# Start-up reordering: query/key weight split by head pair, new PSUM bank plan for masks, positions and first angles, and moved vector work before the attention loop

A Trainium2 kernel in raw Bass, reviewed for correctness before it was run.

## The reference

~~~python
import numpy as np
import jax
import jax.numpy as jnp
def _softmax(x, axis=-1):
    return jax.nn.softmax(x, axis=axis)
def _gelu(x):
    return jax.nn.gelu(x, approximate=True)
def _silu(x):
    return jax.nn.silu(x)
def _sigmoid(x):
    return jax.nn.sigmoid(x)
def _layernorm(x, axis=-1, eps=1e-05):
    m = jnp.mean(x, axis=axis, keepdims=True)
    v = jnp.var(x, axis=axis, keepdims=True)
    return (x - m) / jnp.sqrt(v + eps)
def _scatter_add(tgt, idx, src, axis=0):
    return tgt.at[idx].add(src)
def _segment_sum(src, seg, n):
    return jax.ops.segment_sum(src, seg, n)
kernel_name = 'mk_adaln_d1_jaxref_r8_506a92'
def setup_inputs(seed: int=0):
    np.random.seed(seed)
    _w = jnp.asarray
    def _L0_attn_setup():
        import jax, jax.numpy as jnp
        import numpy as np
        EMBED = 128
        H = 16
        KV = 4
        D = 64
        K_NODES = 4
        TOP_K = 2
        MAXLEN = 1024
        BASE = 10000.0
        SCALE = D ** (-0.5)
        NEG = -1000000000.0
        def _rotate_half(t):
            h = t.shape[-1] // 2
            return jnp.concatenate([-t[..., h:], t[..., :h]], axis=-1)
        def _rope_cache():
            inv_freq = 1.0 / BASE ** (jnp.arange(0, D, 2, dtype=jnp.float32) / D)
            t = jnp.arange(MAXLEN, dtype=jnp.float32)
            freqs = t[:, None] * inv_freq[None, :]
            emb = jnp.concatenate([freqs, freqs], axis=-1)
            return (jnp.cos(emb), jnp.sin(emb))
        key = jax.random.key(seed)
        ks = jax.random.split(key, 6)
        B, N = (1, 256)
        x = jax.random.normal(ks[0], (B, N, EMBED), jnp.float32)
        wq = 0.02 * jax.random.normal(ks[1], (EMBED, H * D), jnp.float32)
        wk = 0.02 * jax.random.normal(ks[2], (EMBED, KV * D), jnp.float32)
        wv = 0.02 * jax.random.normal(ks[3], (EMBED, KV * D), jnp.float32)
        wr = 0.02 * jax.random.normal(ks[4], (EMBED, H * K_NODES), jnp.float32)
        wo = 0.02 * jax.random.normal(ks[5], (H * D, EMBED), jnp.float32)
        return {'x': x, 'wq': wq, 'wk': wk, 'wv': wv, 'wr': wr, 'wo': wo}
    _L0_attn_in = _L0_attn_setup()
    def _L0_ffn_setup():
        import jax, jax.numpy as jnp
        import numpy as np
        DIM = 128
        HID = 512
        E = 8
        TOPK = 2
        ALPHA = 2.0
        B, T = (1, 256)
        DOWN_SCALE = 0.01
        key = jax.random.key(seed)
        ks = jax.random.split(key, 8)
        s = 1.0 / np.sqrt(DIM)
        sh = 1.0 / np.sqrt(HID)
        return {'x': jax.random.normal(ks[0], (B, T, DIM), jnp.float32), 'w_router': jax.random.uniform(ks[1], (DIM, E), jnp.float32, -s, s), 'w_up': jax.random.uniform(ks[2], (E - 1, DIM, HID), jnp.float32, -s, s), 'w_gate': jax.random.uniform(ks[3], (E - 1, DIM, HID), jnp.float32, -s, s), 'w_down': jax.random.normal(ks[4], (E - 1, HID, DIM), jnp.float32) * DOWN_SCALE, 'ws_up': jax.random.uniform(ks[5], (DIM, HID), jnp.float32, -s, s), 'ws_gate': jax.random.uniform(ks[6], (DIM, HID), jnp.float32, -s, s), 'ws_down': jax.random.normal(ks[7], (HID, DIM), jnp.float32) * DOWN_SCALE}
    _L0_ffn_in = _L0_ffn_setup()
    _L0_c = _w((lambda *s: np.random.randn(*s).astype(np.float32) * 0.05)(4, 128))
    _L0_wmod = _w((lambda *s: np.random.randn(*s).astype(np.float32) * 0.05)(128, 6 * 128) * 128 ** (-0.5))
    _d = {'L0_attn_x': _L0_attn_in['x'], 'L0_attn_wq': _L0_attn_in['wq'], 'L0_attn_wk': _L0_attn_in['wk'], 'L0_attn_wv': _L0_attn_in['wv'], 'L0_attn_wr': _L0_attn_in['wr'], 'L0_attn_wo': _L0_attn_in['wo'], 'L0_ffn_w_router': _L0_ffn_in['w_router'], 'L0_ffn_w_up': _L0_ffn_in['w_up'], 'L0_ffn_w_gate': _L0_ffn_in['w_gate'], 'L0_ffn_w_down': _L0_ffn_in['w_down'], 'L0_ffn_ws_up': _L0_ffn_in['ws_up'], 'L0_ffn_ws_gate': _L0_ffn_in['ws_gate'], 'L0_ffn_ws_down': _L0_ffn_in['ws_down'], 'L0_c': _L0_c, 'L0_wmod': _L0_wmod}
    _x0 = _d['L0_attn_x']
    _d['L0_attn_x'] = jax.random.normal(jax.random.fold_in(jax.random.key(seed), 1), (4, 512, 128), dtype=_x0.dtype)
    del _x0
    return _d
def reference(L0_attn_x, L0_attn_wq, L0_attn_wk, L0_attn_wv, L0_attn_wr, L0_attn_wo, L0_ffn_w_router, L0_ffn_w_up, L0_ffn_w_gate, L0_ffn_w_down, L0_ffn_ws_up, L0_ffn_ws_gate, L0_ffn_ws_down, L0_c, L0_wmod):
    def _L0_attn_ref(x, wq, wk, wv, wr, wo):
        import jax, jax.numpy as jnp
        import numpy as np
        EMBED = 128
        H = 16
        KV = 4
        D = 64
        K_NODES = 4
        TOP_K = 2
        MAXLEN = 1024
        BASE = 10000.0
        SCALE = D ** (-0.5)
        NEG = -1000000000.0
        def _rotate_half(t):
            h = t.shape[-1] // 2
            return jnp.concatenate([-t[..., h:], t[..., :h]], axis=-1)
        def _rope_cache():
            inv_freq = 1.0 / BASE ** (jnp.arange(0, D, 2, dtype=jnp.float32) / D)
            t = jnp.arange(MAXLEN, dtype=jnp.float32)
            freqs = t[:, None] * inv_freq[None, :]
            emb = jnp.concatenate([freqs, freqs], axis=-1)
            return (jnp.cos(emb), jnp.sin(emb))
        B, N, _ = x.shape
        G = H // KV
        q = (x @ wq).reshape(B, N, H, D).transpose(0, 2, 1, 3)
        k = (x @ wk).reshape(B, N, KV, D).transpose(0, 2, 1, 3)
        v = (x @ wv).reshape(B, N, KV, D).transpose(0, 2, 1, 3)
        k = jnp.repeat(k, G, axis=1)
        v = jnp.repeat(v, G, axis=1)
        logits = (x @ wr).reshape(B, N, H, K_NODES).transpose(0, 2, 1, 3)
        tk_vals, tk_idx = jax.lax.top_k(logits, TOP_K)
        tk_w = jax.nn.softmax(tk_vals, axis=-1)
        member = jax.nn.one_hot(tk_idx, K_NODES, dtype=jnp.float32).sum(axis=-2) > 0
        m_i = member.astype(jnp.int32)
        pos = jnp.cumsum(m_i, axis=2) - m_i
        cos_c, sin_c = _rope_cache()
        causal = jnp.tril(jnp.ones((N, N), dtype=bool))
        outs = []
        for n in range(K_NODES):
            p = pos[..., n]
            c = cos_c[p]
            s = sin_c[p]
            qr = q * c + _rotate_half(q) * s
            kr = k * c + _rotate_half(k) * s
            scores = jnp.einsum('bhid,bhjd->bhij', qr, kr) * SCALE
            mk = member[..., n][:, :, None, :]
            scores = jnp.where(causal[None, None] & mk, scores, NEG)
            probs = jax.nn.softmax(scores, axis=-1)
            outs.append(jnp.einsum('bhij,bhjd->bhid', probs, v))
        outs = jnp.stack(outs, axis=3)
        gathered = jnp.take_along_axis(outs, tk_idx[..., None], axis=3)
        y = (tk_w[..., None] * gathered).sum(axis=3)
        y = y.transpose(0, 2, 1, 3).reshape(B, N, H * D)
        return y @ wo
    def _L0_ffn_ref(x, w_router, w_up, w_gate, w_down, ws_up, ws_gate, ws_down):
        import jax, jax.numpy as jnp
        import numpy as np
        DIM = 128
        HID = 512
        E = 8
        TOPK = 2
        ALPHA = 2.0
        B, T = (1, 256)
        DOWN_SCALE = 0.01
        logits = x @ w_router
        probs = jax.nn.softmax(logits.astype(jnp.float32), axis=-1).astype(logits.dtype)
        topk_vals, topk_idx = jax.lax.top_k(probs, TOPK)
        up = jnp.einsum('btd,edh->ebth', x, w_up)
        gate = jax.nn.silu(jnp.einsum('btd,edh->ebth', x, w_gate))
        exp_out = jnp.einsum('ebth,ehd->ebtd', up * gate, w_down)
        out = jnp.zeros_like(x)
        eids = jnp.arange(E - 1)
        for i in range(TOPK - 1):
            idx_i = topk_idx[..., i]
            sel = (idx_i[None, :, :] == eids[:, None, None]).astype(x.dtype)
            gathered = jnp.einsum('ebt,ebtd->btd', sel, exp_out)
            out = out + ALPHA * topk_vals[..., i:i + 1] * gathered
        shared = x @ ws_up * jax.nn.silu(x @ ws_gate) @ ws_down
        return out + shared
    x = L0_attn_x
    mod = (_silu(L0_c) @ L0_wmod).reshape(L0_c.shape[0], 6, 1, -1)
    sa, ca, ga, sb, cb, gb = (mod[:, 0], mod[:, 1], mod[:, 2], mod[:, 3], mod[:, 4], mod[:, 5])
    ga = (2 * (ga >= 0) - 1) * jnp.maximum(jnp.abs(ga), 0.25)
    gb = (2 * (gb >= 0) - 1) * jnp.maximum(jnp.abs(gb), 0.25)
    h = _layernorm(x, axis=-1) * (1 + ca) + sa
    x = x + ga * _L0_attn_ref(h, L0_attn_wq, L0_attn_wk, L0_attn_wv, L0_attn_wr, L0_attn_wo)
    h = _layernorm(x, axis=-1) * (1 + cb) + sb
    x = x + gb * _L0_ffn_ref(h, L0_ffn_w_router, L0_ffn_w_up, L0_ffn_w_gate, L0_ffn_w_down, L0_ffn_ws_up, L0_ffn_ws_gate, L0_ffn_ws_down)
    return x
_drawn_inputs = setup_inputs
def setup_inputs(seed=0):
    import zlib
    import numpy as np
    out = dict(_drawn_inputs(seed))
    spreads = {}
    factors = {'L0_attn_wq': 8.0,
     'L0_attn_wk': 8.0,
     'L0_attn_wv': 8.0,
     'L0_attn_wr': 8.0,
     'L0_attn_wo': 8.0,
     'L0_ffn_w_router': 8.0,
     'L0_ffn_w_up': 8.0,
     'L0_ffn_w_gate': 8.0,
     'L0_ffn_w_down': 8.0,
     'L0_ffn_ws_up': 5.525,
     'L0_ffn_ws_gate': 5.678,
     'L0_ffn_ws_down': 5.49,
     'L0_c': 4.473,
     'L0_wmod': 4.666}
    for name, (base, spread) in spreads.items():
        noise = np.random.default_rng([zlib.crc32(name.encode()), seed]).standard_normal(out[name].shape)
        drawn = base * np.exp(spread * noise) if base else spread * noise
        out[name] = jnp.asarray(drawn.astype(out[name].dtype))
    for name, factor in factors.items():
        out[name] = (out[name] * factor).astype(out[name].dtype)
    return out
~~~

## The kernel before

This version passed the check below.

Parts that the change does not touch are left out, as marked.

~~~python
from contextlib import ExitStack
import concourse.bass as bass
from concourse import mybir
import numpy as np
F32 = mybir.dt.float32
F16 = mybir.dt.float16
U32 = mybir.dt.uint32
ALU = mybir.AluOpType
ACT = mybir.ActivationFunctionType
AX_X = mybir.AxisListType.X
P = 128
B, T, DIM = 4, 512, 128
H, KV, HD, NODES = 16, 4, 64, 4
TB = T // P
NT = B * TB
NH = B * H
STEPS = NH * TB
HALF = HD // 2
SPAN = 8
PAIRS = H // 2
GROUP = H // KV
E, HID = 8, 512
SORTED = (B * T + (E - 1) * (P - 1)) // P
ROW = DIM + 2
TOKENS = B * T
UNITS, PIECES, PIECE = E, 6, 256
LAST = (B - 1) * TB
BIG = 32768.0
MAGIC = 12582912.0
TURN = 2.0 ** 14
TURN_ALL = float(np.float32(TURN / (2 * np.pi)))
TURN_HIGH = 2607.0
TURN_LOW = float(np.float32(TURN / (2 * np.pi) - TURN_HIGH))
TWO_PI = float(np.float32(2 * np.pi))
EPS = 1e-5
def block_kernel(nc, x, wq, wk, wv, wr, wo, w_router, w_up, w_gate, w_down, ws_up, ws_gate, ws_down,
                 c, wmod, inv_freq, out):
    ctx = ExitStack()
    with ctx:
        def sb(name, shape, dt=F32):
            return ctx.enter_context(nc.sbuf_tensor(name, shape, dt))
        def sem(name):
            return ctx.enter_context(nc.semaphore(name))
        ctx.enter_context(nc.allow_non_contiguous_dma(reason="small transposed loads"))
        psum = ctx.enter_context(nc.psum_tensor("psum", [P, 8, 512], F32))
# ... lines 46 to 83 left out
        NS = NT * H
# ... lines 85 to 92 left out
        RED = int(np.sum(_rotary_frequencies()[0] * (T - 1) >= 3.14))
        COLS = 2 * SPAN
        posT = sb("posT", [P, TOKENS], F16)
        PIECED = 3 * 2 * COLS
# ... lines 97 to 104 left out
        R = [sb(f"R{u}", [P, TB, 2, 3, HD]) for u in range(2)]
# ... lines 106 to 109 left out
        QK = sb("QK", [P, 2, 3, T])
        QK_flat = QK[:, :, :, :].rearrange("p u j t -> p (u j t)")
        mk = sb("mk", [P, B, 3, T], F16)
        RING = 2
# ... lines 114 to 152 left out
        halves_d = nc.dram_tensor("weight_halves", [UNITS, P, 2, 3, HID], F16, kind="Internal").ap()
        xs_d = nc.dram_tensor("sorted_rows", [SORTED * P + TOKENS, ROW], F32, kind="Internal").ap()
        yt_d = nc.dram_tensor("expert_rows", [TOKENS + SORTED * P, DIM], F32, kind="Internal").ap()
        w_sh = R[0][:, :, :, :, :].rearrange("p t e j d -> p (t e j d)").bitcast(F16).rearrange(
            "p (l k n) -> p l k n", l=2, k=3)
        AHEAD, UPS, DNS = 4, 3, 4
# ... lines 159 to 206 left out
        S = {n: sem(n) for n in names}
# ... lines 208 to 263 left out
        def _(sp):
# ... lines 265 to 275 left out
            for dst, src in ((w_v32, wv),
                             (w_o[:, :, :], wo.rearrange("(c p) n -> p c n", p=P)), (w_rt[:, :], w_router)):
                sp.dma_start(dst, src).then_inc(S["loaded"], 16)
            sp.wait_ge(S["zero_set"], 2)
            sp.dma_start(xs_d[0:SORTED * P, :].rearrange("(t p) c -> p t c", p=P), zero_rows[:, :, :]
# ... lines 281 to 283 left out
            def load_piece(i):
                src = piece(i // PIECES, i % PIECES)[0]
                dst = wst[:, :] if i % PIECES < 4 else wst[:, :].rearrange("p (c n) -> p c n", c=2)
                sp.dma_start(dst, src).then_inc(S["w_in"], 16)
            def keep_piece(i):
                sp.wait_ge(S["w_lo"], i + 1)
                sp.dma_start(piece(i // PIECES, i % PIECES)[1], whl[:, :, :]).then_inc(S["w_out"], 16)
            sp.wait_ge(S["mk_ev"], 6)
            sp.wait_ge(S["zeros_done"], 2 * RING + 1)
            for n in range(NH):
# ... lines 294 to 337 left out
        def _(pool):
# ... lines 339 to 370 left out
            pool.affine_select(out=row_of[:, :, :], in_=row_of[:, :, :], compare_op=ALU.not_equal, fill=1.0, base=0,
                               pattern=[[-2 * COLS, 3], [-1, 2 * COLS]], channel_multiplier=1).then_inc(S["ident_done"], 1)
            def split_rows(i, high, low, src):
                pool.tensor_copy(high, src).then_inc(S["hs_hi"], 1)
                pool.wait_ge(S["hs_hi"], i + 1)
                pool.tensor_tensor(low, src, high, ALU.subtract).then_inc(S["hs_lo"], 1)
            pool.wait_ge(S["wr_in"], 32)
            pool.wait_ge(S["loaded"], 16 * 7)
            w_two = w_qk[:, :, :, :].rearrange("p l h c -> p l (h c)")
            split_rows(0, w_two[:, 0, :], w_two[:, 1, :], w_qk32)
            split_rows(1, w_v[:, 0, :], w_v[:, 1, :], w_v32)
            pool.wait_ge(S["h_ready"], 1)
            split_rows(2, halves_of(0)[:, 0, :], halves_of(0)[:, 1, :], hT[:, 0:T])
            pool.wait_ge(S["lg_mm"], 2)
            pool.wait_ge(S["sel_a"], 4)
            for e in range(2):
                if e == 1:
                    pool.wait_ge(S["sel_b"], 1)
                pool.tensor_copy(sel16[:, e, :].rearrange("p (a n) -> p a n", n=NODES), sel[:, :, e, :]
                                 ).then_inc(S["sel_cp"], 1)
            def rotate(n, part):
                u, tiles, h = n % 2, slice(n // H * TB, n // H * TB + TB), n % H
                def over_slot(t_):
                    return t_.unsqueeze(2).to_broadcast([P, TB, HD])
                if part == 0:
                    pool.wait_ge(S["prod_done"], 4 * n + 4)
                    if n >= 2:
                        pool.wait_ge(S["t_done"], TB * (n - 1))
                    for half, op in ((0, ALU.subtract), (1, ALU.add)):
                        def halves(t_, a):
# ... lines 401 to 434 left out
            def split(i):
# ... lines 436 to 438 left out
                pool.tensor_copy(whl[:, 0, :], wst[:, :]).then_inc(S["w_hi"], 1)
                pool.wait_ge(S["w_hi"], i + 1)
                pool.tensor_tensor(whl[:, 1, :], wst[:, :], whl[:, 0, :], ALU.subtract).then_inc(S["w_lo"], 1)
            for k in range(STEPS + 1):
                n, s = k // TB, k % TB
                if s == 1 and 0 <= n - RING < UNITS * PIECES:
                    split(n - RING)
                if s == 3 and 4 <= n < 4 + (B - 1) * TB:
                    b, cols = (n - 4) // TB + 1, slice((n - 4) % TB * P, (n - 4) % TB * P + P)
                    split_rows(n - 1, halves_of(b)[:, 0, cols], halves_of(b)[:, 1, cols], hT[:, b * T:(b + 1) * T][:, cols])
                m, part = (n + 2, s - 2) if s >= 2 else (n + 1, s + 2)
                if m < NH:
                    rotate(m, part)
                if k >= 1:
                    coefficients(k - 1)
            pool.wait_ge(S["acc_done"], STEPS)
            pool.wait_ge(S["t_done"], STEPS)
            pool.tensor_copy(gcol4[:, :, :], mod[:, 5, :].unsqueeze(2).to_broadcast([P, B, P])).then_inc(S["gc_done"], 1)
            for b in range(1, B):
                cols = slice(b * T, (b + 1) * T)
                pool.wait_ge(S["h_ready"], B + b + 1)
                pool.tensor_copy(h2[:, 0, cols], h2T[:, cols]).then_inc(S["h2_copy"], 1)
                pool.wait_ge(S["h2_copy"], b)
                pool.tensor_tensor(h2[:, 1, cols], h2T[:, cols], h2[:, 0, cols], ALU.subtract).then_inc(S["h2_low"], 1)
            pool.wait_ge(S["wo_mm"], 2 * B)
            pool.iota(hrows[:, :, DIM + 1].bitcast(U32), [[P, NT]], base=0, channel_multiplier=1
# ... lines 465 to 469 left out
            for t_ in range(NT):
                pool.wait_ge(S["hr_ev"], t_ // TB + 1)
                pool.indirect_dma_start(xs_d[:, :], bass.IndirectOffsetOnAxis(ap=place_u[:, t_:t_ + 1], axis=0),
                                        hrows[:, t_, :], None).then_inc(S["sent"], 16)
            def up_weights(j):
                e = pool.value_load(ids_u[0:1, j:j + 1], min_val=0, max_val=E - 2)
# ... lines 476 to 479 left out
            def send_row(j):
                pool.wait_ge(S["y_row"], j + 1)
                pool.indirect_dma_start(
                    yt_d[:, :], bass.IndirectOffsetOnAxis(ap=xrows[:, j, DIM + 1:DIM + 2].bitcast(U32), axis=0),
                    yrows[j % 4], None).then_inc(S[f"y_out{j % 4}"], 16)
            pool.wait_ge(S["ud_in"], 16 * (E - 1))
            pool.wait_ge(S["ids_done"], 1)
# ... lines 487 to 495 left out
        def _(act):
            def mask_rows(r):
                for kinds, sign in ((slice(0, 1), 1.0), (slice(1, 3), -1.0)):
                    t_ = mring[:, r, kinds, :]
# ... lines 500 to 505 left out
            act.wait_ge(S["c_in"], 48)
            act.activation(c_e[:, :], c_t[:, :], ACT.Exp, scale=-1.0).then_inc(S["c_exp"], 1)
            act.preload_act_table(ACT.Sqrt)
            act.activation(zero_rows[:, :, :], zero[:, :].unsqueeze(2).to_broadcast([P, SORTED, ROW]), ACT.Copy
# ... lines 510 to 522 left out
            for t_ in range(NT):
                if t_ % TB >= 2:
                    act.activation(xn[:, t_, :], x1[:, t_, :], ACT.Identity, bias=rs[:, 2, t_:t_ + 1],
                                   scale=rs[:, 1, t_:t_ + 1]).then_inc(S["xn_a"], 1)
            act.wait_ge(S["mod_done"], 3)
            for b in range(B):
                modulate(0, b, bank[b][:, :])
            for i in range(2):
                act.wait_ge(S["lg_mm"], i + 1)
                act.activation(lg[:, i * 512:(i + 1) * 512], bank[4 + i][:, :], ACT.Copy).then_inc(S["lg_ev"], 1)
            act.preload_act_table(ACT.Silu)
            act.wait_ge(S["ga_mm"], 1)
            act.activation(garow[:, :, :].rearrange("p b d -> p (b d)"), psM[:, :], ACT.Copy).then_inc(S["ga_ev"], 1)
            def keep_value(g):
                act.wait_ge(S["v_mm"], g + 1)
                act.activation(v_b[:, g % 3, :, :].rearrange("p t d -> p (t d)"), psM[:, 0:TB * HD], ACT.Copy
                               ).then_inc(S["v_ev"], 1)
            keep_value(0)
            def keep_mask(i):
                kind, half = i // 2, i % 2
                act.wait_ge(S["mk_t"], i + 1)
                act.activation(mk[0:HD, half * 2:half * 2 + 2, kind, :],
                               bank16[(0, 1, 2, 3, 6, 0)[i]][0:HD, :].rearrange("p (b t) -> p b t", b=2), ACT.Copy,
                               scale=BIG).then_inc(S["mk_ev"], 1)
            def keep_positions(b):
                act.wait_ge(S["row_mm"], b + 1)
                act.activation(posT[0:PIECED, b * T:(b + 1) * T], bank[(4, 4, 6, 0)[b]][0:PIECED, :], ACT.Copy, scale=1.0 / TURN
                               ).then_inc(S["row_ev"], 1)
            def trigonometry(j):
                sine, cosine = [trig[:, j % 2, i, :, :, :, :].rearrange("p h t s f -> p (h t s f)") for i in range(2)]
                act.wait_ge(S["ang_abs"], TB * (3 * j + 1))
                if j:
                    act.activation(sine, sine, ACT.Sin, scale=-TWO_PI).then_inc(S["trig_done"], 1)
                act.activation(cosine, cosine, ACT.Sin, scale=-TWO_PI, bias=half_pi[:, 0:1]).then_inc(S["trig_done"], 1)
            for i in range(4):
                keep_mask(i)
            keep_positions(0)
            keep_mask(4)
            keep_mask(5)
            for t_ in range(TB):
                act.wait_ge(S["ang_abs"], t_ + 1)
                act.activation(trig[:, 0, 0, :, t_, :, :].rearrange("p h s f -> p h (s f)"),
                               bank[(5, 1, 2, 3)[t_]][:, :].rearrange("p (h c) -> p h c", h=SPAN), ACT.Sin, scale=-TWO_PI
                               ).then_inc(S["trig_done"], 1)
            for b in range(1, B):
                keep_positions(b)
            trigonometry(0)
            act.wait_ge(S["w_step"], 3)
            act.activation(lmax[:, 0, :], lmax[:, 0, :], ACT.Tanh, scale=0.5).then_inc(S["w_tanh"], 1)
            act.wait_ge(S["w_tanh"], 1)
            for e in range(2):
                act.activation(wslot[:, :, e], lmax[:, 0, :], ACT.Identity, scale=0.5 - e, bias=one_half[:, 0:1]
                               ).then_inc(S["w_done"], 1)
            act.preload_act_table(ACT.Exp)
            def keep_qk(i):
                n, tb = i // TB, i % TB
                act.wait_ge(S["t_done"], i + 1)
                if i and copies_of_vector(i - 1):
                    act.wait_ge(S["t_ev"], i)
                act.activation(QK[:, n % 2, :, tb * P:(tb + 1) * P], turn_bank(("t", i))[:, 0:3 * P].rearrange("p (j t) -> p j t", j=3),
                               ACT.Copy, scale=HD ** -0.25).then_inc(S["t_ev"], 1)
            def move_pt(k):
                n, ib = k // TB, k % TB
# ... lines 586 to 591 left out
                act.activation(accT[:, n % 3, 0:w, ib * P:(ib + 1) * P],
                               turn_bank(("pt", k))[:, 0:w * P].rearrange("p (j i) -> p j i", j=w), ACT.Copy).then_inc(S["pt_ev"], 1)
            def exponentials(k):
                w = (k % TB + 1) * P
# ... lines 596 to 612 left out
            def keep_y(p):
                act.wait_ge(S["pv_done"], p + 1)
                if p >= PAIRS:
                    act.wait_ge(S["wo_mm"], p // (PAIRS // 2) - 1)
                act.activation(yT[:, p % PAIRS, :], psM[:, :] if p < NH // 2 - 1 else bank[1][:, :], ACT.Copy
                               ).then_inc(S["y_ev"], 1)
# ... lines 619 to 646 left out
            act.wait_ge(S["h_ready"], B + 1)
            act.activation(h2[:, 0, 0:T], h2T[:, 0:T], ACT.Copy).then_inc(S["h0_copy"], 1)
            modulate(1, 1, bank[5][:, :])
            modulate(1, 2, bank[6][:, :])
            act.wait_ge(S["gb_mm"], 1)
            act.wait_ge(S["x1_done"], 2 * B)
            act.activation(garow[:, :, :].rearrange("p b d -> p (b d)"), bank[5][:, :], ACT.Copy).then_inc(S["gb_ev"], 1)
            deviations(2, LAST, NT)
            act.preload_act_table(ACT.Silu)
# ... lines 656 to 660 left out
            def upper_half(i):
                act.wait_ge(S["hid_done"], i + 1)
                if i >= 2:
                    act.wait_ge(S["down_mm"], i - 1)
                act.activation(hid16[i % 2][:, 0, :], hidden[i % 2], ACT.Copy).then_inc(S["hid_hi"], 1)
            def sorted_high(g):
                w = min(4, SORTED - 4 * g) * P
                act.wait_ge(S["xt_mm"], g + 1)
                act.activation(xsT[:, 0, 4 * g * P:4 * g * P + w], bank[4 + g % 2][:, 0:w], ACT.Copy).then_inc(S["xt_hi"], 1)
            def expert_row(j):
                act.wait_ge(S["down_mm"], 16 + j + 1)
                if j >= 4:
                    act.wait_ge(S[f"y_out{j % 4}"], 16 * (j // 4))
                act.activation(yrows[j % 4], bank[6 + j % 2][:, 0:P], ACT.Copy,
                               scale=xrows[:, j, DIM:DIM + 1]).then_inc(S["y_row"], 1)
            for i in range(16):
                gate(i)
# ... lines 678 to 704 left out
        def _(dve):
# ... lines 706 to 723 left out
            def normalize(turn, t0, t1):
# ... lines 725 to 740 left out
                for t_ in range(t0, t1):
                    if turn == 0 and t_ % TB >= 2:
                        continue
                    dve.tensor_scalar(xn[:, t_, :], x1[:, t_, :], mv[:, t_, 0:1], rs[:, 1, t_:t_ + 1],
                                      ALU.subtract, ALU.mult).then_inc(S["xn_done"], 1)
            statistics(0, 0, NT)
            variances(0, 0, NT)
# ... lines 748 to 757 left out
            dve.wait_ge(S["mod_sign"], 2)
            dve.tensor_scalar(gmag[:, :, :], gmag[:, :, :], 0.25, None, ALU.max).then_inc(S["mod_mag"], 1)
            dve.wait_ge(S["mod_mag"], 1)
            dve.scalar_tensor_tensor(g_raw, gsign[:, :, :], -1.0, gmag[:, :, :], ALU.add, ALU.mult
# ... lines 762 to 766 left out
            def turn_pieces():
                dve.wait_ge(S["c_in"], 48)
                dve.tensor_copy(f_high16, freq[:, :]).then_inc(S["turn_step"], 1)
                dve.tensor_scalar(g16[:, 0, :], freq[:, :], TURN_ALL, None, ALU.mult).then_inc(S["turn_step"], 1)
                dve.wait_ge(S["ident_done"], 8)
                dve.tensor_reduce(in_piece, row_of, AX_X, ALU.add).then_inc(S["turn_step"], 1)
                dve.tensor_reduce(in_block, row_of.rearrange("p i c -> p c i"), AX_X, ALU.add).then_inc(S["turn_step"], 1)
                dve.wait_ge(S["turn_step"], 2)
                dve.tensor_tensor(f_low, freq[:, :], f_high16, ALU.subtract).then_inc(S["turn_step"], 1)
                dve.scalar_tensor_tensor(g_rest, f_high16, TURN_HIGH, g16[:, 0, :], ALU.mult, ALU.subtract
                                         ).then_inc(S["turn_step"], 1)
# ... lines 778 to 783 left out
                dve.wait_ge(S["turn_step"], 9)
                dve.tensor_tensor(g16[:, 2, :], g_rest, g16[:, 1, :], ALU.subtract).then_inc(S["turn_step"], 1)
                dve.wait_ge(S["turn_step"], 10)
                dve.tensor_scalar(g_first, g16[:, 0, :], in_piece[:, 0:1], None, ALU.mult).then_inc(S["turn_step"], 1)
                dve.tensor_scalar(g_later, g16[:, 1, :], in_piece[:, 1:2], None, ALU.mult).then_inc(S["turn_step"], 1)
                dve.wait_ge(S["turn_step"], 12)
                dve.scalar_tensor_tensor(g_later, g16[:, 2, :], in_piece[:, 2:3], g_later, ALU.mult, ALU.add
# ... lines 791 to 793 left out
                dve.wait_ge(S["turn_step"], 14)
                def table(dst, g, f0, f1, sign):
                    n = f1 - f0
                    dve.scalar_tensor_tensor(dst, in_block.unsqueeze(2).to_broadcast([P, 2 * COLS, n]), sign,
# ... lines 798 to 805 left out
            L = lg.rearrange("p (a n) -> p a n", n=NODES)
            M = member
# ... lines 808 to 818 left out
            for n, (v, op) in enumerate(((1.5, ALU.is_gt), (0.5, ALU.is_gt), (-0.5, ALU.is_gt), (1.5, ALU.is_lt))):
                dve.tensor_scalar(M[:, :, n], sc[:, n, :], v, None, op).then_inc(S["l_mem"], 1)
            dve.wait_ge(S["l_mem"], 4)
            dve.tensor_copy(member16.rearrange("p (a n) -> p a n", n=NODES), M[:, :, :]).then_inc(S["mem16"], 1)
            sA, sB = sel[:, :, 0, :], sel[:, :, 1, :]
            dve.tensor_tensor(sA[:, :, 1], M[:, :, 1], M[:, :, 0], ALU.is_gt).then_inc(S["sel_a"], 1)
            dve.tensor_tensor(sA[:, :, 2], M[:, :, 2], M[:, :, 3], ALU.mult).then_inc(S["sel_a"], 1)
            dve.tensor_copy(sA[:, :, 0:4:3], M[:, :, 0:4:3]).then_inc(S["sel_a"], 1)
            dve.wait_ge(S["sel_a"], 3)
            dve.tensor_scalar(sA[:, :, 3], sA[:, :, 3], 0.0, None, ALU.mult).then_inc(S["sel_a"], 1)
            dve.wait_ge(S["sel_a"], 4)
            dve.tensor_tensor(sB, M[:, :, :], sA, ALU.subtract).then_inc(S["sel_b"], 1)
            dve.wait_ge(S["sel_b"], 1)
            for i in range(2):
                dve.wait_ge(S["pos_mm"], i + 1)
                a0, a1 = i * NS // 2, (i + 1) * NS // 2
                for e in range(2):
                    dve.tensor_tensor(prod[:, a0:a1, e, :], bank[4 + i][:, :].rearrange("p (a n) -> p a n", n=NODES),
                                      sel[:, a0:a1, e, :], ALU.mult).then_inc(S["pr_pos"], 1)
            for e, i in ((0, 0), (1, 1)):
                dve.scalar_tensor_tensor(code[:, :, e], sel[:, :, e, i], -2.0, sel[:, :, e, i + 1], ALU.mult,
                                         ALU.subtract).then_inc(S["code_p"], 1)
            dve.wait_ge(S["code_p"], 2)
            for e, v in ((0, 0.5), (1, 1.5)):
                dve.tensor_scalar(code[:, :, e], code[:, :, e], v, None, ALU.add).then_inc(S["code_e"], 1)
            dve.wait_ge(S["code_e"], 2)
            dve.tensor_tensor(lmax[:, 1, :], code[:, :, 0], code[:, :, 1], ALU.subtract).then_inc(S["gap_done"], 1)
            dve.wait_ge(S["gap_done"], 1)
            dve.scalar_tensor_tensor(cgap[:, :], lmax[:, 1, :], 6.0, lmax[:, 1, :], ALU.add, ALU.mult
                                     ).then_inc(S["gap_done"], 1)
            dve.wait_ge(S["gap_done"], 2)
            dve.tensor_scalar(cgap[:, :], cgap[:, :], 11.0, -1.0 / 6.0, ALU.add, ALU.mult).then_inc(S["codes_done"], 1)
            def angle_place(j, t_, i):
                return trig[:, j % 2, i, :, t_, :, :].rearrange("p h s f -> p h (s f)")
            def over_heads(b_):
                return b_[:, :].rearrange("p (h c) -> p h c", h=SPAN)
            for t_ in range(TB):
                dve.wait_ge(S["ang_mm"], t_ + 1)
                y_ = over_heads(bank[(5, 1, 2, 3)[t_]])
                dve.tensor_scalar(angle_place(0, t_, 1).bitcast(U32), y_.bitcast(U32), 0x7FFFFFFF, None, ALU.bitwise_and).then_inc(S["ang_abs"], 1)
            dve.tensor_tensor(dif, sA, sB, ALU.subtract).then_inc(S["w_step"], 1)
            dve.wait_ge(S["w_step"], 1)
            dve.tensor_tensor(dif, dif, L, ALU.mult).then_inc(S["w_step"], 1)
            dve.wait_ge(S["w_step"], 2)
            dve.tensor_reduce(lmax[:, 0, :], dif, AX_X, ALU.add).then_inc(S["w_step"], 1)
            rounded = over_heads(round16)
            def keep_angles(a):
                if a == 0:
                    dve.wait_ge(S["zero_done"], 32)
                turn = over_heads(turn_bank(("a", a)))
                dve.wait_ge(S["ang_mm"], TB + a + 1)
                dve.tensor_scalar(rounded, turn, MAGIC, MAGIC, ALU.add, ALU.subtract).then_inc(S["ang_abs"], 1)
                dve.wait_ge(S["ang_abs"], TB + 3 * a + 1)
                dve.tensor_tensor(angle_place(a // TB + 1, a % TB, 0), turn, rounded, ALU.subtract).then_inc(S["ang_abs"], 1)
            def size_angles(a):
                dve.wait_ge(S["ang_abs"], TB + 3 * a + 2)
                dve.tensor_scalar(angle_place(a // TB + 1, a % TB, 1).bitcast(U32),
                                  angle_place(a // TB + 1, a % TB, 0).bitcast(U32), 0x7FFFFFFF, None, ALU.bitwise_and
                                  ).then_inc(S["ang_abs"], 1)
            def products(n, e):
                dve.wait_ge(S["qk_mm"], n + 1)
                dve.wait_ge(S["trig_done"], TB + 1 + 2 * (n // SPAN))
                if n >= 1 and e == 0:
                    dve.wait_ge(S["add_done"], 2 * n)
                src = psM.rearrange("p (t j f) -> p t j f", t=TB, f=HALF)
                for i, dst in ((1, pc), (0, ps)):
                    table = trig[:, n // SPAN % 2, i, n % SPAN, :, e, :]
                    dve.tensor_tensor(dst[:, :, e, :].rearrange("p t (j f) -> p t j f", f=HALF), src,
                                      table.unsqueeze(2).to_broadcast([P, TB, 4, HALF]), ALU.mult
                                      ).then_inc(S["prod_done"], 1)
            for n in range(2):
                for e in range(2):
                    products(n, e)
            def row_max(k):
                if k % TB < 2:
                    dve.wait_ge(S["scores_done"], 2 * k + 2)
                    dve.tensor_reduce(negmax[k % 4][:, :], score_pair(k), AX_X, ALU.max, negate=True
                                      ).then_inc(S["negmax_done"], 2)
                    return
                w = (k % TB + 1) * P
                for e in range(2):
                    dve.wait_ge(S["scores_done"], 2 * k + e + 1)
# ... lines 901 to 922 left out
            def keep_qk(i):
# ... lines 924 to 926 left out
                dve.tensor_scalar(QK[:, n % 2, :, tb * P:(tb + 1) * P], turn_bank(("t", i))[:, 0:3 * P].rearrange("p (j t) -> p j t", j=3),
                                  HD ** -0.25, None, ALU.mult).then_inc(S["t_ev"], 1)
            def move_pt(k):
                n, ib = k // TB, k % TB
# ... lines 931 to 990 left out
            def choose():
                dve.wait_ge(S["r_mm"], 1)
                dve.tensor_copy(rl[:, :, :].rearrange("p t e -> p (t e)"), bank[4][:, 0:NT * E]).then_inc(S["r_ev"], 1)
                dve.wait_ge(S["r_ev"], 1)
                dve.tensor_reduce(rm[:, 0, :], rl[:, :, :], AX_X, ALU.max).then_inc(S["r_step"], 1)
                dve.wait_ge(S["r_step"], 1)
                top = rm[:, 0, :].unsqueeze(2).to_broadcast([P, NT, E])
                dve.tensor_tensor(rr[:, 1, :, :], rl[:, :, :], top, ALU.is_ge).then_inc(S["r_step"], 1)
                dve.tensor_tensor(rr[:, 0, :, :], rl[:, :, :], top, ALU.subtract).then_inc(S["r_sub"], 1)
                dve.wait_ge(S["r_step"], 2)
                dve.tensor_tensor(rr[:, 2, :, :], rr[:, 1, :, :], rank8[:, :].unsqueeze(1).to_broadcast([P, NT, E]),
# ... lines 1002 to 1016 left out
            def find_places():
# ... lines 1018 to 1037 left out
                dve.wait_ge(S["place_step"], 8)
                dve.tensor_reduce(place, rr[:, 2, :, :], AX_X, ALU.add).then_inc(S["place_step"], 1)
                dve.wait_ge(S["place_step"], 9)
                dve.tensor_copy(place_u, place).then_inc(S["place_done"], 1)
            def find_experts():
                dve.tensor_tensor(passed, below[:, 1:E].unsqueeze(1).to_broadcast([P, SORTED, E - 1]),
                                  tile_no[:, :].unsqueeze(2).to_broadcast([P, SORTED, E - 1]), ALU.is_le).then_inc(S["ids_step"], 1)
                dve.wait_ge(S["ids_step"], 1)
                dve.tensor_reduce(ids, passed, AX_X, ALU.add).then_inc(S["ids_step"], 1)
                dve.wait_ge(S["ids_step"], 2)
                dve.tensor_scalar(ids_u, ids, float(E - 2), None, ALU.min).then_inc(S["ids_done"], 1)
            def down_weights(j):
                e = dve.value_load(ids_u[0:1, j:j + 1], min_val=0, max_val=E - 2)
# ... lines 1051 to 1059 left out
            dve.wait_ge(S["h0_copy"], 1)
            dve.tensor_tensor(h2[:, 1, 0:T], h2T[:, 0:T], h2[:, 0, 0:T], ALU.subtract).then_inc(S["h0_low"], 1)
            normalize(2, LAST, NT)
            hidden_row(0)
# ... lines 1064 to 1103 left out
        def _(pe):
# ... lines 1105 to 1110 left out
            pe.wait_ge(S["ident_done"], 7)
            def norm_rows(turn, b, dst):
                if turn:
                    pe.wait_ge(S["xn_done"], NT // 2 + (b + 1) * TB)
# ... lines 1115 to 1136 left out
            pe.wait_ge(S["ga_ev"], 1)
            def three(dst, w, x_, start, stop):
                for j, (wl, xl) in enumerate(((0, 0), (0, 1), (1, 0))):
                    mm_ = pe.matmul(dst, w[wl], x_[xl], start=start and j == 0, stop=stop and j == 2)
                return mm_
            def rows_of(b, tb):
                return [halves_of(b)[:, l, tb * P:(tb + 1) * P] for l in range(2)]
            def project_value(g):
                b = g // KV
                pe.wait_ge(S["hs_lo"], 3 + TB * b)
                for tb in range(TB):
                    mm_ = three(psM[:, tb * HD:(tb + 1) * HD], rows_of(b, tb),
                                [w_v[:, l, (g % KV) * HD:(g % KV + 1) * HD] for l in range(2)], True, True)
                mm_.then_inc(S["v_mm"], 1)
            def project(n):
                b, h = n // H, n % H
                pe.wait_ge(S["hs_lo"], 3 + TB * b)
                for tb in range(TB):
                    mm_ = three(psM[:, tb * P:(tb + 1) * P], rows_of(b, tb), [w_qk[:, l, h, :] for l in range(2)], True, True)
                mm_.then_inc(S["qk_mm"], 1)
            project_value(0)
            pe.wait_ge(S["lg_ev"], 2)
            pe.wait_ge(S["mem16"], 1)
            for i in range(2):
                for b in (2 * i, 2 * i + 1):
                    for to in range(TB):
# ... lines 1163 to 1165 left out
                                            member16[:, (b * TB + ti) * 64:(b * TB + ti + 1) * 64],
                                            start=(ti == 0), stop=(ti == to))
                mm_.then_inc(S["pos_mm"], 1)
            pe.wait_ge(S["v_ev"], 1)
            project(0)
            def mask_rows(i):
                kind, half = i // 2, i % 2
                if kind:
                    pe.wait_ge(S["sel_cp"], kind)
                if i == 5:
                    pe.wait_ge(S["mk_ev"], 1)
                src = member16 if kind == 0 else sel16[:, kind - 1, :]
                dst = bank16[(0, 1, 2, 3, 6, 0)[i]]
                for t_ in range(NT // 2):
                    tile = half * NT // 2 + t_
                    mm_ = pe.transpose(dst[0:HD, t_ * P:(t_ + 1) * P], src[:, tile * 64:(tile + 1) * 64], ident16[:, :])
                mm_.then_inc(S["mk_t"], 1)
            def position_rows(b):
                pe.wait_ge(S["pr_pos"], 2 if b < 2 else 4)
                if b == 1:
                    pe.wait_ge(S["row_ev"], 1)
                elif b >= 2:
                    pe.wait_ge(S["mk_ev"], b + 3)
                dst = bank[(4, 4, 6, 0)[b]]
                for tb in range(TB):
                    for n in range(NODES):
                        for i in range(3):
                            mm_ = pe.matmul(dst[i * 2 * COLS:(i + 1) * 2 * COLS, tb * P:(tb + 1) * P],
                                            prod_cols[:, b * TB + tb, :, n], ident16[:, :],
                                            start=n == 0, stop=n == NODES - 1)
                mm_.then_inc(S["row_mm"], 1)
            def negative_turns(dst, j, t_):
                b, half = j // 2, j % 2
                at = posT[0:PIECED, b * T + t_ * P:b * T + (t_ + 1) * P]
# ... lines 1200 to 1202 left out
                return pe.matmul(y_[:, :, 0:RED], at, turns_[1], start=False, stop=True)
            def angles(dst, j, t_):
                b, half = j // 2, j % 2
                at = posT[0:PIECED, b * T + t_ * P:b * T + (t_ + 1) * P]
                y_ = dst[:, :].rearrange("p (c f) -> p c f", f=HALF)
                high, low = y_[:, :, 0:RED], y_[:, :, RED:HALF]
                turns_ = [t_[0:PIECED, half * COLS:(half + 1) * COLS, :] for t_ in (turns_all, turns_off, turns_low)]
                pe.matmul(high, at, turns_[0], start=True, stop=False)
                pe.matmul(low, at, turns_[1][:, :, RED:HALF], start=False, stop=False)
                for i in range(2):
                    pe.matmul(high, identbig[:, :], whole[:, i:i + 1].unsqueeze(2).to_broadcast([P, COLS, RED]),
                              start=False, stop=False)
                pe.matmul(high, at, turns_[1][:, :, 0:RED], start=False, stop=False)
                return pe.matmul(high, at, turns_[2], start=False, stop=True)
            for i in range(4):
                mask_rows(i)
            position_rows(0)
            mask_rows(4)
            mask_rows(5)
            pe.wait_ge(S["turn_step"], 18)
            pe.wait_ge(S["row_ev"], 1)
            pe.wait_ge(S["pr_pos"], 4)
            pe.wait_ge(S["mk_ev"], 4)
            for t_ in range(TB):
                angles(bank[(5, 1, 2, 3)[t_]], 0, t_).then_inc(S["ang_mm"], 1)
            for b in range(1, B):
                position_rows(b)
            pe.wait_ge(S["mk_ev"], 6)
            pe.wait_ge(S["prod_done"], 4)
            project(1)
            pe.wait_ge(S["prod_done"], 8)
            project(2)
            def flip(i):
                n, tb = i // TB, i % TB
                u = n % 2
                pe.wait_ge(S["q_done"], n + 1)
                pe.wait_ge(S["k_done"], n + 1)
                wait_turn(pe, ("t", i))
                psT = turn_bank(("t", i))
                for e in range(2):
# ... lines 1243 to 1282 left out
            def last_rows(p0, p1):
                if p0 == PAIRS // 2:
                    pe.wait_ge(S["y_ev"], PAIRS * (B - 1) + PAIRS - 1)
                    pe.matmul(psM.rearrange("p (a e) -> p a e", e=E), ident16[:, :],
                              one16[:, NT:NT + 1, :].to_broadcast([P, T // E, E]), start=True, stop=False)
                for p in range(p0, p1):
                    pe.wait_ge(S["y_ev"], PAIRS * (B - 1) + p + 1)
                    for tb in range(TB):
                        mm_ = pe.matmul(psM[:, tb * P:(tb + 1) * P], yT[:, p, tb * P:(tb + 1) * P], w_o[:, p, :],
# ... lines 1292 to 1294 left out
            def attention_rows(i):
                h0, h1 = i % 2 * PAIRS // 2, (i % 2 + 1) * PAIRS // 2
                pe.wait_ge(S["y_ev"], PAIRS // 2 * (i + 1))
                pe.wait_ge(S["prod_done"], 4 * min(NH, H // 2 * (i + 1) + 7))
                for tb in range(TB):
# ... lines 1300 to 1302 left out
                mm_.then_inc(S["wo_mm"], 1)
            pe.wait_ge(S["row_ev"], B)
            flip(0)
            flip(1)
            for k in range(STEPS + 2 * TB):
# ... lines 1308 to 1314 left out
                if angle_tile(k) is not None:
                    a = angle_tile(k)
                    wait_turn(pe, ("a", a))
                    negative_turns(turn_bank(("a", a)), a // TB + 1, a % TB).then_inc(S["ang_mm"], 1)
                if k == STEPS + 1:
                    last_rows(PAIRS // 2, PAIRS - 1)
# ... lines 1321 to 1470 left out
_INS = ['L0_attn_x', 'L0_attn_wq', 'L0_attn_wk', 'L0_attn_wv', 'L0_attn_wr', 'L0_attn_wo', 'L0_ffn_w_router',
        'L0_ffn_w_up', 'L0_ffn_w_gate', 'L0_ffn_w_down', 'L0_ffn_ws_up', 'L0_ffn_ws_gate', 'L0_ffn_ws_down',
        'L0_c', 'L0_wmod']
_OUTS = [((B, T, DIM), 'float32')]
# ... lines 1475 to 1478 left out
def kernel(**inputs):
# ... lines 1480 to 1485 left out
    for name in _INS:
        a = _np.ascontiguousarray(inputs[name])
        arrays[f"in_{name}_dram"] = a
        args.append(nc.dram_tensor(f"in_{name}_dram", a.shape, _mybir.dt.from_np(a.dtype), kind="ExternalInput").ap())
    f = _rotary_frequencies()
    arrays["rotary_frequencies_dram"] = f
    args.append(nc.dram_tensor("rotary_frequencies_dram", f.shape, _mybir.dt.from_np(f.dtype), kind="ExternalInput").ap())
    for i, (shape, dtype) in enumerate(_OUTS):
        dt = _mybir.dt.from_np(_np.dtype(dtype))
        args.append(nc.dram_tensor(f"out_{i}_dram", shape, dt, kind="ExternalOutput").ap())
# ... lines 1496 to 1500 left out
~~~

## The change

The change brings the first head's rotary products forward. Pool splits only the first two heads' query/key weights before the value weights and the first rows. The other seven pairs fill later gaps, and projections from head 2 on wait for all `SPLITS` splits. The tensor engine computes the first angle tiles right after the first two mask transposes and the first position rows; the remaining masks and positions follow, rotating through banks 0, 5 and 4. On the vector engine the angle magnitudes move ahead of the code arithmetic, and the routing-weight product and sum move between `products(0, e)` and `products(1, e)`.

~~~diff
--- before.py
+++ after.py
@@ -23,8 +23,9 @@
 SORTED = (B * T + (E - 1) * (P - 1)) // P
 ROW = DIM + 2
 TOKENS = B * T
 UNITS, PIECES, PIECE = E, 6, 256
+SPLITS = PAIRS + 2
 LAST = (B - 1) * TB
 BIG = 32768.0
 MAGIC = 12582912.0
 TURN = 2.0 ** 14
@@ -376,19 +377,26 @@
                 pool.tensor_tensor(low, src, high, ALU.subtract).then_inc(S["hs_lo"], 1)
             pool.wait_ge(S["wr_in"], 32)
             pool.wait_ge(S["loaded"], 16 * 7)
             w_two = w_qk[:, :, :, :].rearrange("p l h c -> p l (h c)")
-            split_rows(0, w_two[:, 0, :], w_two[:, 1, :], w_qk32)
+            def split_heads(i, pair):
+                cols = slice(pair * 4 * HD, (pair + 1) * 4 * HD)
+                split_rows(i, w_two[:, 0, cols], w_two[:, 1, cols], w_qk32[:, cols])
+            split_heads(0, 0)
             split_rows(1, w_v[:, 0, :], w_v[:, 1, :], w_v32)
             pool.wait_ge(S["h_ready"], 1)
             split_rows(2, halves_of(0)[:, 0, :], halves_of(0)[:, 1, :], hT[:, 0:T])
+            for pair in range(1, 4):
+                split_heads(2 + pair, pair)
             pool.wait_ge(S["lg_mm"], 2)
             pool.wait_ge(S["sel_a"], 4)
             for e in range(2):
                 if e == 1:
                     pool.wait_ge(S["sel_b"], 1)
                 pool.tensor_copy(sel16[:, e, :].rearrange("p (a n) -> p a n", n=NODES), sel[:, :, e, :]
                                  ).then_inc(S["sel_cp"], 1)
+            for pair in range(4, PAIRS):
+                split_heads(2 + pair, pair)
             def rotate(n, part):
                 u, tiles, h = n % 2, slice(n // H * TB, n // H * TB + TB), n % H
                 def over_slot(t_):
                     return t_.unsqueeze(2).to_broadcast([P, TB, HD])
@@ -444,9 +452,9 @@
                 if s == 1 and 0 <= n - RING < UNITS * PIECES:
                     split(n - RING)
                 if s == 3 and 4 <= n < 4 + (B - 1) * TB:
                     b, cols = (n - 4) // TB + 1, slice((n - 4) % TB * P, (n - 4) % TB * P + P)
-                    split_rows(n - 1, halves_of(b)[:, 0, cols], halves_of(b)[:, 1, cols], hT[:, b * T:(b + 1) * T][:, cols])
+                    split_rows(SPLITS + n - 4, halves_of(b)[:, 0, cols], halves_of(b)[:, 1, cols], hT[:, b * T:(b + 1) * T][:, cols])
                 m, part = (n + 2, s - 2) if s >= 2 else (n + 1, s + 2)
                 if m < NH:
                     rotate(m, part)
                 if k >= 1:
@@ -541,33 +549,36 @@
             def keep_mask(i):
                 kind, half = i // 2, i % 2
                 act.wait_ge(S["mk_t"], i + 1)
                 act.activation(mk[0:HD, half * 2:half * 2 + 2, kind, :],
-                               bank16[(0, 1, 2, 3, 6, 0)[i]][0:HD, :].rearrange("p (b t) -> p b t", b=2), ACT.Copy,
+                               bank16[(0, 0, 0, 5, 0, 5)[i]][0:HD, :].rearrange("p (b t) -> p b t", b=2), ACT.Copy,
                                scale=BIG).then_inc(S["mk_ev"], 1)
             def keep_positions(b):
                 act.wait_ge(S["row_mm"], b + 1)
-                act.activation(posT[0:PIECED, b * T:(b + 1) * T], bank[(4, 4, 6, 0)[b]][0:PIECED, :], ACT.Copy, scale=1.0 / TURN
+                act.activation(posT[0:PIECED, b * T:(b + 1) * T], bank[4][0:PIECED, :], ACT.Copy, scale=1.0 / TURN
                                ).then_inc(S["row_ev"], 1)
             def trigonometry(j):
                 sine, cosine = [trig[:, j % 2, i, :, :, :, :].rearrange("p h t s f -> p (h t s f)") for i in range(2)]
                 act.wait_ge(S["ang_abs"], TB * (3 * j + 1))
                 if j:
                     act.activation(sine, sine, ACT.Sin, scale=-TWO_PI).then_inc(S["trig_done"], 1)
                 act.activation(cosine, cosine, ACT.Sin, scale=-TWO_PI, bias=half_pi[:, 0:1]).then_inc(S["trig_done"], 1)
-            for i in range(4):
-                keep_mask(i)
+            keep_mask(0)
+            keep_mask(1)
             keep_positions(0)
-            keep_mask(4)
-            keep_mask(5)
             for t_ in range(TB):
                 act.wait_ge(S["ang_abs"], t_ + 1)
                 act.activation(trig[:, 0, 0, :, t_, :, :].rearrange("p h s f -> p h (s f)"),
-                               bank[(5, 1, 2, 3)[t_]][:, :].rearrange("p (h c) -> p h c", h=SPAN), ACT.Sin, scale=-TWO_PI
+                               bank[(6, 1, 2, 3)[t_]][:, :].rearrange("p (h c) -> p h c", h=SPAN), ACT.Sin, scale=-TWO_PI
                                ).then_inc(S["trig_done"], 1)
-            for b in range(1, B):
-                keep_positions(b)
             trigonometry(0)
+            keep_mask(2)
+            keep_mask(3)
+            keep_positions(1)
+            keep_mask(4)
+            keep_positions(2)
+            keep_mask(5)
+            keep_positions(3)
             act.wait_ge(S["w_step"], 3)
             act.activation(lmax[:, 0, :], lmax[:, 0, :], ACT.Tanh, scale=0.5).then_inc(S["w_tanh"], 1)
             act.wait_ge(S["w_tanh"], 1)
             for e in range(2):
@@ -834,8 +845,17 @@
                 a0, a1 = i * NS // 2, (i + 1) * NS // 2
                 for e in range(2):
                     dve.tensor_tensor(prod[:, a0:a1, e, :], bank[4 + i][:, :].rearrange("p (a n) -> p a n", n=NODES),
                                       sel[:, a0:a1, e, :], ALU.mult).then_inc(S["pr_pos"], 1)
+            dve.tensor_tensor(dif, sA, sB, ALU.subtract).then_inc(S["w_step"], 1)
+            def angle_place(j, t_, i):
+                return trig[:, j % 2, i, :, t_, :, :].rearrange("p h s f -> p h (s f)")
+            def over_heads(b_):
+                return b_[:, :].rearrange("p (h c) -> p h c", h=SPAN)
+            for t_ in range(TB):
+                dve.wait_ge(S["ang_mm"], t_ + 1)
+                y_ = over_heads(bank[(6, 1, 2, 3)[t_]])
+                dve.tensor_scalar(angle_place(0, t_, 1).bitcast(U32), y_.bitcast(U32), 0x7FFFFFFF, None, ALU.bitwise_and).then_inc(S["ang_abs"], 1)
             for e, i in ((0, 0), (1, 1)):
                 dve.scalar_tensor_tensor(code[:, :, e], sel[:, :, e, i], -2.0, sel[:, :, e, i + 1], ALU.mult,
                                          ALU.subtract).then_inc(S["code_p"], 1)
             dve.wait_ge(S["code_p"], 2)
@@ -847,21 +867,8 @@
             dve.scalar_tensor_tensor(cgap[:, :], lmax[:, 1, :], 6.0, lmax[:, 1, :], ALU.add, ALU.mult
                                      ).then_inc(S["gap_done"], 1)
             dve.wait_ge(S["gap_done"], 2)
             dve.tensor_scalar(cgap[:, :], cgap[:, :], 11.0, -1.0 / 6.0, ALU.add, ALU.mult).then_inc(S["codes_done"], 1)
-            def angle_place(j, t_, i):
-                return trig[:, j % 2, i, :, t_, :, :].rearrange("p h s f -> p h (s f)")
-            def over_heads(b_):
-                return b_[:, :].rearrange("p (h c) -> p h c", h=SPAN)
-            for t_ in range(TB):
-                dve.wait_ge(S["ang_mm"], t_ + 1)
-                y_ = over_heads(bank[(5, 1, 2, 3)[t_]])
-                dve.tensor_scalar(angle_place(0, t_, 1).bitcast(U32), y_.bitcast(U32), 0x7FFFFFFF, None, ALU.bitwise_and).then_inc(S["ang_abs"], 1)
-            dve.tensor_tensor(dif, sA, sB, ALU.subtract).then_inc(S["w_step"], 1)
-            dve.wait_ge(S["w_step"], 1)
-            dve.tensor_tensor(dif, dif, L, ALU.mult).then_inc(S["w_step"], 1)
-            dve.wait_ge(S["w_step"], 2)
-            dve.tensor_reduce(lmax[:, 0, :], dif, AX_X, ALU.add).then_inc(S["w_step"], 1)
             rounded = over_heads(round16)
             def keep_angles(a):
                 if a == 0:
                     dve.wait_ge(S["zero_done"], 32)
@@ -885,11 +892,16 @@
                     table = trig[:, n // SPAN % 2, i, n % SPAN, :, e, :]
                     dve.tensor_tensor(dst[:, :, e, :].rearrange("p t (j f) -> p t j f", f=HALF), src,
                                       table.unsqueeze(2).to_broadcast([P, TB, 4, HALF]), ALU.mult
                                       ).then_inc(S["prod_done"], 1)
-            for n in range(2):
-                for e in range(2):
-                    products(n, e)
+            for e in range(2):
+                products(0, e)
+            dve.wait_ge(S["w_step"], 1)
+            dve.tensor_tensor(dif, dif, L, ALU.mult).then_inc(S["w_step"], 1)
+            dve.wait_ge(S["w_step"], 2)
+            dve.tensor_reduce(lmax[:, 0, :], dif, AX_X, ALU.add).then_inc(S["w_step"], 1)
+            for e in range(2):
+                products(1, e)
             def row_max(k):
                 if k % TB < 2:
                     dve.wait_ge(S["scores_done"], 2 * k + 2)
                     dve.tensor_reduce(negmax[k % 4][:, :], score_pair(k), AX_X, ALU.max, negate=True
@@ -1142,16 +1154,16 @@
             def rows_of(b, tb):
                 return [halves_of(b)[:, l, tb * P:(tb + 1) * P] for l in range(2)]
             def project_value(g):
                 b = g // KV
-                pe.wait_ge(S["hs_lo"], 3 + TB * b)
+                pe.wait_ge(S["hs_lo"], SPLITS + TB * b if g else 3)
                 for tb in range(TB):
                     mm_ = three(psM[:, tb * HD:(tb + 1) * HD], rows_of(b, tb),
                                 [w_v[:, l, (g % KV) * HD:(g % KV + 1) * HD] for l in range(2)], True, True)
                 mm_.then_inc(S["v_mm"], 1)
             def project(n):
                 b, h = n // H, n % H
-                pe.wait_ge(S["hs_lo"], 3 + TB * b)
+                pe.wait_ge(S["hs_lo"], SPLITS + TB * b if n >= 2 else 3)
                 for tb in range(TB):
                     mm_ = three(psM[:, tb * P:(tb + 1) * P], rows_of(b, tb), [w_qk[:, l, h, :] for l in range(2)], True, True)
                 mm_.then_inc(S["qk_mm"], 1)
             project_value(0)
@@ -1171,23 +1183,23 @@
             def mask_rows(i):
                 kind, half = i // 2, i % 2
                 if kind:
                     pe.wait_ge(S["sel_cp"], kind)
-                if i == 5:
-                    pe.wait_ge(S["mk_ev"], 1)
+                if i == 3:
+                    pe.wait_ge(S["pr_pos"], 4)
+                elif i:
+                    pe.wait_ge(S["mk_ev"], (1, 2, 0, 3, 4)[i - 1])
                 src = member16 if kind == 0 else sel16[:, kind - 1, :]
-                dst = bank16[(0, 1, 2, 3, 6, 0)[i]]
+                dst = bank16[(0, 0, 0, 5, 0, 5)[i]]
                 for t_ in range(NT // 2):
                     tile = half * NT // 2 + t_
                     mm_ = pe.transpose(dst[0:HD, t_ * P:(t_ + 1) * P], src[:, tile * 64:(tile + 1) * 64], ident16[:, :])
                 mm_.then_inc(S["mk_t"], 1)
             def position_rows(b):
                 pe.wait_ge(S["pr_pos"], 2 if b < 2 else 4)
-                if b == 1:
-                    pe.wait_ge(S["row_ev"], 1)
-                elif b >= 2:
-                    pe.wait_ge(S["mk_ev"], b + 3)
-                dst = bank[(4, 4, 6, 0)[b]]
+                if b:
+                    pe.wait_ge(S["row_ev"], b)
+                dst = bank[4]
                 for tb in range(TB):
                     for n in range(NODES):
                         for i in range(3):
                             mm_ = pe.matmul(dst[i * 2 * COLS:(i + 1) * 2 * COLS, tb * P:(tb + 1) * P],
@@ -1213,24 +1225,25 @@
                     pe.matmul(high, identbig[:, :], whole[:, i:i + 1].unsqueeze(2).to_broadcast([P, COLS, RED]),
                               start=False, stop=False)
                 pe.matmul(high, at, turns_[1][:, :, 0:RED], start=False, stop=False)
                 return pe.matmul(high, at, turns_[2], start=False, stop=True)
-            for i in range(4):
-                mask_rows(i)
+            mask_rows(0)
+            mask_rows(1)
             position_rows(0)
-            mask_rows(4)
-            mask_rows(5)
             pe.wait_ge(S["turn_step"], 18)
             pe.wait_ge(S["row_ev"], 1)
-            pe.wait_ge(S["pr_pos"], 4)
-            pe.wait_ge(S["mk_ev"], 4)
             for t_ in range(TB):
-                angles(bank[(5, 1, 2, 3)[t_]], 0, t_).then_inc(S["ang_mm"], 1)
-            for b in range(1, B):
-                position_rows(b)
-            pe.wait_ge(S["mk_ev"], 6)
+                angles(bank[(6, 1, 2, 3)[t_]], 0, t_).then_inc(S["ang_mm"], 1)
+            mask_rows(2)
+            mask_rows(3)
+            position_rows(1)
+            mask_rows(4)
+            position_rows(2)
+            mask_rows(5)
             pe.wait_ge(S["prod_done"], 4)
             project(1)
+            position_rows(3)
+            pe.wait_ge(S["mk_ev"], 6)
             pe.wait_ge(S["prod_done"], 8)
             project(2)
             def flip(i):
                 n, tb = i // TB, i % TB
~~~

## The check

The check is the build for the chip, then a run in the instruction-level simulator with its race detector on. The run must end, and the outputs must be finite and agree with the reference within bounds. The ways it can end:

A. it passes
B. a data race: two accesses to the same memory (SBUF, PSUM or DRAM) that nothing orders, a PSUM bank conflict among them
C. a semaphore race: a wait that different increments can meet, or an increment or clear that is not ordered with a wait and can change what the wait sees
D. deadlock or hang: instructions wait on each other for ever, whether the build finds the cycle, the simulator stops, or the run times out
E. NaN or inf turns up in an output or on the way
F. wrong values: finite, but they differ from the reference by more than the check allows
G. a read of memory that was never written or still holds another tile's data, or an access out of bounds
H. the build refuses the kernel: no space, an operand or instruction that the hardware rules do not allow, or a check of the builder such as low-precision accumulation
I. the chip stops the program with an error

## The review, before the run

**Split counts (`hs_hi`, `hs_lo`).** The call indices are 0, 1, 2, then `2 + pair` for pairs 1..7, which gives 3..9. That is ten calls, and `SPLITS = PAIRS + 2 = 10`. Later calls use `SPLITS + n - 4`, so n = 4..15 gives 10..21 with no gap. Batch b is ready at 10 + 4b, which is the wait `SPLITS + TB * b`. Heads 0 and 1 and value group 0 wait for 3: pair 0, `w_v` and the rows of batch 0. A pair is `4 * HD` = 256 columns, two heads of 128, so `project(1)` stays inside pair 0. `project(2)` waits for 10. Safe.

**Bank 0.** It carries masks 0, 1, 2 and 4. `mask_rows(1)`, `(2)` and `(4)` wait for `mk_ev` 1, 2 and 3, which are the evacuations of masks 0, 1 and 2. ACT evacuates in index order, so the counts name the right readers. Modulation's earlier reads of banks 0..3 finish before the logits, which need every `hT` row.

**Bank 5.** `mask_rows(3)` waits for `pr_pos` 4, after both DVE reads of the position sums. `mask_rows(5)` waits for `mk_ev` 4. Safe.

**Bank 4.** All four position blocks use it. The first waits for `pr_pos` 2, the later ones for `row_ev` b. `prod` is half filled at `pr_pos` 2, which covers batches 0 and 1; batches 2 and 3 wait for 4. Safe.

**Banks 6, 1, 2, 3 (angles).** No mask lands there now, so dropping `mk_ev` 4 is consistent. Bank 6 formerly took `mask_rows(4)`, guarded by `sel_cp` 2. Any earlier DVE or ACT reader is now ordered by `pr_pos` 2 or `row_ev` 1. DVE and ACT readers of each angle bank remain ordered by `ang_abs`. Before `flip(0)`, PE waits for `mk_ev` 6, `prod_done` 8 and `row_ev` B, which frees every bank.

**Written bits.** Each angle group opens with `start=True` on its bank. Per the Trainium skill's PSUM page this clears the bits of the whole bank over the written quadrants. The following `low` matmul without start therefore overwrites.

**Deadlock.** ACT's order (masks 0, 1, position 0, sines, cosine, masks 2, 3, position 1, mask 4, position 2, mask 5, position 3) matches PE's order. PE holds position 3 until `prod_done` 4. Those products need `qk_mm` 1 and `trig_done` 5, both already issued without later ACT work. Pool's `sel_cp` needs only the logits and selections. `products(1, 0)` needs `add_done` 2, and Pool's first rotation needs `prod_done` 4. No cycle appears.

**Vector order.** `w_step` still goes 1, 2, 3 with its waits, and ACT's Tanh waits for 3. `code` and `dif` read `sel` but do not write it. The arithmetic is unchanged.

**Least trusted: storage lifetimes.** `w_qk32`, `lg`, `dif` and `member16` are used as views whose backing storage is not shown. Formerly `hs_lo` 3 meant all of `w_qk32` had been read, and `products(0)` followed every mask and position. Now Pool still reads `w_qk32` while DVE and ACT write `trig` slot 0 and ACT writes `mk`. `lg` and `dif` must also survive writes to `pc` and `ps`, and `R[0]` may be written from `prod_done` 4 on. `prod` is read by `position_rows(3)` after `project(1)`.

An overlap with those buffers would be a race or clobbered values. Storage in `QK` would be safe, since `flip(0)` follows `project(2)`, behind `hs_lo` 10 and `prod_done` 8. Late-phase buffers would also be safe. Pool's wait for `lg_mm` 2 before writing `sel16` suggests scratch shared with normalization or logits operands, which would be harmless. No visible line shows a harmful overlap.

Chances: A 62%, B 20%, C 2%, D 4%, E 1%, F 6%, G 2%, H 2%, I 1%.
Forecast: A.

## The result

The version passed the check. It also gave the right result on a Trainium2 chip.

## Which parts matter

Each of these was run through the same check:

- the change without its part at lines 889 to 1153 (from `for n in range(2):`) of the kernel before: deadlocked ("DeadlockException: Deadlock detected! / simulate(): machine quiescent with 17 timeline(s) still parked — deadlock: /   core 0 I-11226: parked on SemWait { wait: SyncWait { sync_type: semaphore, id: 170, ant_name: Some("t_ev"), wait_mode: sem_ge_imm, wait_value: Some(1), wait_reg: None }, receive_overhead_ns: 12 }")
- the change without its part at lines 1175 to 1233 (from `if i == 5:`) of the kernel before: failed with a data race ("PsumBankConflict: PSUM bank conflict (core 0): PE WRITE(psum) and the earlier Activation READ(psum) both use PSUM bank 0, partitions 0-31, and nothing orders them: the earlier instruction is Activation instruction #25 and engine PE is only synchronized with Activation instructions through #24. Two engines may not access one 2048-byte PSUM bank within the same 32-partition quadrant at the same time, reads included and whether or not their bytes overlap (here partitions 0-63 on Activation and 0-63 on PE): the bank is one single-ported RAM per partition and")

## Why

**Bank 0.** Masks 0, 1, 2 and 4 now share bank 0. The tensor engine waits through `pe.wait_ge(S["mk_ev"], (1, 2, 0, 3, 4)[i - 1])`: mask 1 for count 1, mask 2 for 2, mask 4 for 3. ACT evacuates in index order, so those counts are the copies of masks 0, 1 and 2, each the previous reader of the bank.

The run without the part from `if i == 5:` kept the old tensor-engine plan against ACT's new bank list. It failed with a PSUM conflict on bank 0, partitions 0-63 on both sides. This fits the old mask 5, which wrote bank 0 after only `mk_ev` 1, while ACT's new `keep_mask(1)` also reads bank 0. The report's "only synchronized with Activation instructions through #24" agrees, if #24 is `keep_mask(0)`; the numbering is not printed. For masks 1 and 4, a wait one count too low would leave the same kind of gap (not run); for masks 2 and 5, the tensor engine's earlier waits for `row_ev` 1 and 2 already come after the copy in question in ACT's order.

**Banks 5 and 4.** Mask 3 enters bank 5 behind `pe.wait_ge(S["pr_pos"], 4)`, after the vector engine's position products have read it. Mask 5 follows behind `mk_ev` 4. Every position block after the first waits for `row_ev` b before it writes bank 4 again.

**Banks 6, 1, 2, 3.** No mask uses them now, so dropping the old `mk_ev` 4 before the angles is consistent. Earlier ACT reads, such as modulation, are behind `pe.wait_ge(S["lg_ev"], 2)`, because ACT copies the logits after them. Before `flip(0)`, the tensor engine has waited for `prod_done` 8, `mk_ev` 6 and `row_ev` B. The first products wait for `trig_done` 5, so the angle readers are done.

**Split counts.** Pool makes ten early `split_rows` calls, indices 0 to 9, and `SPLITS` is 10. The loop calls use `SPLITS + n - 4` for n = 4 to 15, which is 10 to 21. Batch b is complete at 10 + 4b, and `project` and `project_value` wait for exactly that. Heads 0 and 1 and value group 0 together need pair 0, the value weights and batch 0, hence 3. Keeping the old `n - 1` would let the wait on `hs_hi` pass on earlier calls' increments (not run).

**The moved sum.** ACT waits on `act.wait_ge(S["w_step"], 3)` before its attention loop. The second and third increments now come between `products(0, e)` and `products(1, e)`. The run without the part from `for n in range(2):` loses them, because the old copies were deleted elsewhere. `w_step` stops at 1 and ACT parks there, ahead of any `keep_qk` call of its own. The reported wait, on `t_ev` for 1, fits a stage downstream of that; the engine of that waiter is not named.

**No cycle in the full version.** `products(0, e)` need `qk_mm` 1 and `trig_done` 5. ACT supplies the latter before masks 2 to 5. `project(1)` waits for `prod_done` 4 and stands behind masks 2 to 5 and positions 1 and 2 on the tensor engine, whose evacuations by ACT do not wait for later products. ACT's evacuation order matches the tensor engine's order of issue.

**Not settled.** The first run also restored the old `hs_lo` waits, and the deadlock hid what those alone would do. Where `w_qk32`, `lg`, `dif` and `member16` are stored is not printed. The pass shows no race there in this schedule, but no printed line shows why.

## On a chip

The version gave the right result on a Trainium2 chip, so the pass held there; one result says nothing of other timings or of speed. The Trainium skill's PSUM page says that engines sharing a bank and quadrant at once raise an error and can return wrong data, so the bank waits matter on silicon too.

## The review in hindsight

The forecast was right. The deciding steps were the bank-by-bank count of `mk_ev`, `pr_pos` and `row_ev` against ACT's evacuation order, and the split count of 10 with batch thresholds 10 + 4b. The second partial run supports the bank 0 step by showing a conflict when the tensor engine's half is left out. The first supports the `w_step` check, though the review only noted the order and did not say that starving ACT's Tanh wait would stop the attention loop.

One argument could have been more direct. Of bank 6, the review said that any earlier reader "is now ordered by `pr_pos` 2 or `row_ev` 1", which holds, since both counts come after the earlier reads in their engines' programs. For ACT's earlier reads of banks 0 to 3 it argued through the logits. The printed line `pe.wait_ge(S["lg_ev"], 2)` closes modulation's reads of banks 0 to 3 directly. The 20% on B rested mainly on storage that is not printed, which was a fair reserve.

## What to carry to other kernels

When PSUM banks are reassigned, change the writer's list, the reader's list and the waits together. For each write, name every previous reader of that bank, on each engine, and the count that proves it finished; mixing an old writer plan with a new reader plan gave a bank conflict here. When increments move within an engine's program, follow their waiter: losing two `w_step` increments surfaced as a deadlock reported on a different semaphore, `t_ev`.
